# A change to a kernel

A Trainium2 kernel in raw Bass for eight cores. Each change is traced through the code before it is run; then its result is given, and at the end why.

## The inputs

From the reference program:

~~~python
kernel_name = 'mk_seq_postln_d1_jaxref_2048_860b9f'
def setup_inputs(seed: int = 0):
    np.random.seed(seed)
    _w = jnp.asarray
    def _L0_attn_setup():
        import jax, jax.numpy as jnp
        import numpy as np
        D_INNER = 2048
        D_STATE = 16
        DT_RANK = 128
        BATCH = 2
        SEQLEN = 2048
        key = jax.random.key(seed)
        ks = jax.random.split(key, 5)
        x = jax.random.normal(ks[0], (BATCH, SEQLEN, D_INNER), dtype=jnp.float32)
        x_proj_w = jax.random.normal(ks[1], (DT_RANK + 2 * D_STATE, D_INNER), dtype=jnp.float32) * (1.0 / np.sqrt(D_INNER))
        dt_proj_w = jax.random.normal(ks[2], (D_INNER, DT_RANK), dtype=jnp.float32) * (1.0 / np.sqrt(DT_RANK))
        dt_proj_b = jax.random.normal(ks[3], (D_INNER,), dtype=jnp.float32) * 0.1
        a_init = jnp.broadcast_to(jnp.arange(1, D_STATE + 1, dtype=jnp.float32)[None, :], (D_INNER, D_STATE))
        A_log = jnp.log(a_init)
        D_param = jnp.ones((D_INNER,), dtype=jnp.float32)
        return {'x': x, 'x_proj_w': x_proj_w, 'dt_proj_w': dt_proj_w, 'dt_proj_b': dt_proj_b, 'A_log': A_log, 'D_param': D_param}
    _L0_attn_in = _L0_attn_setup()
    def _L0_ffn_setup():
        import jax, jax.numpy as jnp
        import numpy as np
        EPS = 1e-07
        CURVATURE = 1.0
        MAX_NORM_RATIO = 0.99
        B, L, N, K = (4, 2048, 2048, 2048)
        def _ternary_init(key, n, k):
            rand = jax.random.normal(key, (n, k), dtype=jnp.float32)
            threshold = 0.5 * jnp.mean(jnp.abs(rand))
            return jnp.where(rand > threshold, 1.0, jnp.where(rand < -threshold, -1.0, 0.0)).astype(jnp.float32)
        key = jax.random.key(seed)
        kx, kw = jax.random.split(key)
        x = jax.random.normal(kx, (B, L, N), dtype=jnp.float32)
        weight = _ternary_init(kw, N, K)
        scale = jnp.full((K,), 1.0 / np.sqrt(N), dtype=jnp.float32)
        return {'x': x, 'weight': weight, 'scale': scale}
    _L0_ffn_in = _L0_ffn_setup()
    _d = {
        "L0_attn_x": _L0_attn_in["x"],
        "L0_attn_x_proj_w": _L0_attn_in["x_proj_w"],
        "L0_attn_dt_proj_w": _L0_attn_in["dt_proj_w"],
        "L0_attn_dt_proj_b": _L0_attn_in["dt_proj_b"],
        "L0_attn_A_log": _L0_attn_in["A_log"],
        "L0_attn_D_param": _L0_attn_in["D_param"],
        "L0_ffn_weight": _L0_ffn_in["weight"],
        "L0_ffn_scale": _L0_ffn_in["scale"],
    }
    _x0 = _d["L0_attn_x"]
    _d["L0_attn_x"] = jax.random.normal(jax.random.fold_in(jax.random.key(seed), 1), (8, 2048, 2048), dtype=_x0.dtype)
    del _x0
    return _d
~~~

## The kernel

This version passes the check below. Parts that the changes do not touch are left out, as marked.

~~~python
import numpy as np
import ml_dtypes
import concourse.bass as bass
import concourse.mybir as mybir
from concourse.bass_utils import run_bass_kernel_spmd
from contextlib import ExitStack
F32 = mybir.dt.float32
BF16 = mybir.dt.bfloat16
AF = mybir.ActivationFunctionType
ALU = mybir.AluOpType
L = 2048
DM = 2048
NST = 16
TL = 512
NCH = L // TL
NDT = DM // 128
NKT = 16
NTB = TL // 128
NP = NST // 2
# ... lines 20 to 26 stand in the diff
RD = 1.0 / DM
SEMS = (
    "const_in", "xpw_in", "dtw_in", "wc0", "wc1", "xq0", "xq1", "xq2",
    "xq3", "bct_in",
    "bc_scr", "ut0", "ut1", "ut2", "rt_in", "et0", "et1", "w0", "w1",
    "out_st", "memsets",
    "crep0", "crep2", "crep4", "crep6", "crep7", "ht0", "ht1", "ht2",
# ... lines 34 to 45 stand in the diff
NTP = len(TP)
LAST = NCH - 1
S_MEAN = 10
# ... lines 49 to 62 stand in the diff
S_XQ = (20, 30, 44, 74)
S_CAST = 4
# ... lines 65 to 70 left out
NR = 26
NG = 5
# ... lines 73 to 96 stand in the diff
    n = st - S_FFN
    return min(max(2 * n, 0, 4 + FFN_STEP * (n - 2)), NKT * (NDT + 1))
def kt_done(kt):
    return next(st for st in range(STEPS) if ffn_at(st) >= 17 * (kt + 1))
def partial_tiles():
    tiles = []
    for kt in range(NKT):
        st = P_FFN + sum(tiles) // P_STEP
        tiles.append(min((st - 16) // NP + 1, NDT - 2))
    return tiles
PART = partial_tiles()
def part_at(st):
# ... lines 109 to 114 stand in the diff
    return ("u_h", j + 1) if j < 2 else ("u", j - 1)
def gth(k):
    j, p = divmod(k, NP)
    return j * len(GP) + GP.index(p) + 1
class K:
    def build(s):
# ... lines 121 to 133 left out
        s.out_d = dr("out", [L, DM], F32, kind="ExternalOutput").ap()
        s.wbf_d = dr("wbf", [NKT, 128, NDT, 128], BF16, kind="Internal").ap()
        s.bcscr_d = dr("bcscr", [NP, 2 * TL], BF16, kind="Internal").ap()
        with ExitStack() as ctx:
            def sb(name, shape, dt):
                return ctx.enter_context(nc.sbuf_tensor(name, shape, dt))
# ... lines 140 to 146 left out
            s.c_scl = sb("c_scl", [128, NKT], F32)
            s.eye_b = sb("eye_b", [128, 128], BF16)
            s.avg_b = sb("avg_b", [128, 128], BF16)
            s.sel_b = sb("sel_b", [128, 1], BF16)
            s.cw_scl = sb("cw_scl", [128, 1], F32)
# ... lines 152 to 158 stand in the diff
            s.x_b = sb("x_b", [128, 24, TL], BF16)
            s.du_b = sb("du_b", [128, TL], BF16)
            s.bc32 = sb("bc32", [32, TL], BF16)
# ... lines 162 to 166 left out
            s.C_rep = sb("C_rep", [128, len(GP), 2, TL], BF16)
# ... lines 168 to 173 left out
            s.rT = sb("rT", [128, NTB, DM], BF16)
            s.w_sl = sb("w_sl", [128, 2, NDT, 128], BF16)
            s.e_k = sb("e_k", [128, 2, TL], BF16)
            s.eT = sb("eT", [128, NTB, DM], BF16)
            s.r2_b = sb("r2_b", [128, DM], F32)
# ... lines 179 to 181 left out
            s.r2_late = (s.r2_b[:], late_a[:, 0:DM], late_a[:, DM:2 * DM],
                         late_b[:, 0:DM])
            s.junk_late = late_b[:, DM:2 * DM]
            pa = ctx.enter_context(nc.psum_tensor("pa", [128, 2048], F32))
# ... lines 186 to 191 stand in the diff
            s.sem = {nm: ctx.enter_context(nc.semaphore(nm)) for nm in SEMS}
# ... lines 193 to 197 left out
            block.vector(s.vector_program)
# ... lines 199 to 206 stand in the diff
        if kt in (9, 10):
            f = s.c_xpw[:].rearrange("p d r -> p (d r)").bitcast(F32)
            return f[:, (kt - 9) * TL:(kt - 8) * TL]
        if kt in (12, 13):
            f = s.c_dtw[:].bitcast(F32)
            return f[:, (kt - 12) * TL:(kt - 11) * TL]
        q = s.part_x(kt)
        return s.x_b[:, q:q + 2, :].rearrange("p s t -> p (s t)").bitcast(F32)
# ... lines 215 to 217 left out
    def w_rest(s, kt):
        if kt % 4 >= 2:
            return s.w_sl[:, kt % 2, :, :]
# ... lines 221 to 233 stand in the diff
        for out, in_ in ((s.c_dtb, s.dtb_d), (s.c_A, s.alog_d),
                         (s.c_dp, s.dp_d), (s.c_scl, s.scl_d),
# ... lines 236 to 238 left out
        s.sync_ut(e, 0)
# ... lines 240 to 246 stand in the diff
                s.load_w(e, c * NKT + st - 2)
# ... lines 248 to 270 left out
            if 0 < c < NCH:
                s.sync_tokens(e, c - 1, st)
# ... lines 273 to 289 stand in the diff
        if off == 0 and 0 <= i < NDT:
            s.sync_rt(e, c, i)
        for kt in range(NKT):
            if st == kt_done(kt):
                n = c * NKT + kt
                e.wait_ge(S["e_ev"], n + 1)
                if kt == 0 and c > 0:
                    e.wait_ge(S["sq"], c * NTB)
                e.dma_start_transpose(
                    out=s.eT[:, :, kt * 128:(kt + 1) * 128],
                    in_=s.e_k[:, n % 2, :]
                ).then_inc(S["et1" if n % 2 else "et0"], 16)
    def sync_et_last(s, e, kt):
        S = s.sem
        n = LAST * NKT + kt
        e.wait_ge(S["e_ev_v"], kt + 1)
        if kt == 0:
            e.wait_ge(S["sq"], LAST * NTB)
        e.dma_start_transpose(
            out=s.eT[:, :, kt * 128:(kt + 1) * 128], in_=s.e_last(kt)
        ).then_inc(S["et1" if n % 2 else "et0"], 16)
# ... lines 311 to 323 stand in the diff
        k = j * NP + TP[w]
        e.wait_ge(S["scan"], k + 1)
# ... lines 326 to 332 left out
        S = s.sem
# ... lines 334 to 346 left out
        S = s.sem
# ... lines 348 to 356 left out
        S = s.sem
# ... lines 358 to 363 left out
    def sync_rt(s, e, c, i):
        S = s.sem
        e.wait_ge(S["r_ev"], c * NDT + i + 1)
        if i == 0 and c > 0:
            e.wait_ge(S["r2"], c * NTB)
        e.dma_start_transpose(
            out=s.rT[:, :, i * 128:(i + 1) * 128],
            in_=s.r_b[:, (c * NDT + i) % NR, :]).then_inc(S["rt_in"], 16)
    def load_w(s, e, g):
        S = s.sem
# ... lines 374 to 385 left out
    def load_w_rest(s, e, kt):
        S = s.sem
        n = PART[kt]
        if kt < 2:
            e.wait_ge(S["ffn_mm"], NCH * NKT)
            e.wait_ge(S["rt_in"], LAST * NDT * 16)
        elif kt < 4:
            e.wait_ge(S["part_mm"], NKT - 3 + kt)
        else:
# ... lines 395 to 401 stand in the diff
        for q in range(4):
# ... lines 403 to 408 left out
        for k in range(NK):
# ... lines 410 to 426 left out
            if c + 1 < NCH and st >= STEPS - NP:
                s.diag_b(e, c + 1, st - (STEPS - NP), S["diag"])
# ... lines 429 to 442 stand in the diff
            e.wait_ge(S["d_mm"], (c * 4 + q - 6) * 4 + 4)
# ... lines 444 to 449 left out
        S = s.sem
# ... lines 451 to 459 left out
        S = s.sem
# ... lines 461 to 469 left out
        S = s.sem
        c, st = divmod(k, STEPS)
# ... lines 472 to 482 left out
        S = s.sem
# ... lines 484 to 492 left out
    def diag_c(s, e, c, w):
        S = s.sem
# ... lines 495 to 497 left out
        e.tensor_tensor(
            s.diagC[:, w, :, :, :],
            s.eye_b[:].unsqueeze(1).unsqueeze(2).broadcast_to(
# ... lines 501 to 508 stand in the diff
            e.wait_ge(row, n_row(c, name))
        if st == S_VAR:
            e.wait_ge(S["mrow_ev"], c + 1)
            tt(t("m2"), t("mean"), t("mean"), ALU.mult).then_inc(row, 1)
            e.wait_ge(S["srr"], (c + 1) * NTB)
            ts(t("srd"), t("srr"), RD, None, ALU.mult).then_inc(row, 1)
            after("srd")
            tt(t("var"), t("srd"), t("m2"), ALU.subtract).then_inc(row, 1)
            after("var")
# ... lines 518 to 535 stand in the diff
            ts(t("a"), t("v"), EPS_F, None, ALU.add).then_inc(row, 1)
# ... lines 537 to 556 stand in the diff
        e.wait_ge(row, n_row(c, "nm", tb))
        tt(t("mm")[:, col], t("nm")[:, col], t("nm")[:, col], ALU.mult
           ).then_inc(row, 1)
        e.wait_ge(row, n_row(c, "mm", tb))
        tt(t("bq")[:, col], t("epse")[:, col], t("mm")[:, col],
           ALU.subtract).then_inc(row, 1)
    def gpsimd_r2(s, e, c, tb):
        S = s.sem
        t = s.t
        row = S["row"]
        col = slice(tb, tb + 1)
# ... lines 568 to 571 left out
        e.tensor_tensor(s.r2_b[:], s.eT[:, tb, :], s.rT[:, tb, :], ALU.add
                        ).then_inc(S["r2"], 1)
        e.tensor_scalar(t("nm0")[:, col], t("r2sum")[:, col], -RD, None,
                        ALU.mult).then_inc(row, 1)
# ... lines 576 to 582 stand in the diff
        col = slice(tb, tb + 1)
        e.wait_ge(S["nmr"], n_a2(LAST - 1, tb))
# ... lines 585 to 606 stand in the diff
        for dt in range(NDT):
# ... lines 608 to 652 left out
        S = s.sem
# ... lines 654 to 665 left out
        S = s.sem
# ... lines 667 to 680 left out
    def tensor_yt(s, e, k):
        S = s.sem
# ... lines 683 to 689 left out
        for tb in range(NTB):
            for n in range(2):
                mm = e.matmul(s.ps_y[:, tb * 128:(tb + 1) * 128],
# ... lines 693 to 697 left out
        S = s.sem
# ... lines 699 to 709 left out
        for tb in range(NTB):
# ... lines 711 to 723 left out
        S = s.sem
# ... lines 725 to 749 left out
    def tensor_ffn(s, e, k, c, st):
        S = s.sem
        if c == 0 and st >= S_SUM and (st - S_SUM) % SUM_GAP == 0:
            g = (st - S_SUM) // SUM_GAP
            if g < NKT:
# ... lines 755 to 757 left out
                for dt in range(NDT):
                    mm = e.matmul(s.ps_f(g)[:, 0:128], s.avg_b[:],
# ... lines 760 to 785 left out
    def mrow_mm(s, e):
        for tb in range(NTB):
            e.matmul(s.ps_m[:, tb:tb + 1],
                     s.mean_b[:, tb * 128:(tb + 1) * 128],
                     s.sel_b[:, 0:1], start=True, stop=True,
                     skip_group_check=True).then_inc(s.sem["mrow_mm"], 1)
    def tensor_part(s, e, st):
        S = s.sem
        for m in range(part_at(st), part_at(st + 1)):
# ... lines 795 to 805 left out
            mm = e.matmul(s.ps_f(kt), s.w_sl[:, g % 2, i, :],
# ... lines 807 to 811 left out
        S = s.sem
# ... lines 813 to 818 left out
    def tensor_rest(s, e):
        S = s.sem
# ... lines 821 to 824 left out
        e.wait_ge(S["mean_ev"], NCH)
# ... lines 826 to 848 stand in the diff
        act = e.activation
        e.wait_ge(S["const_in"], 80)
        act(s.c_A[:], s.c_A[:], AF.Exp).then_inc(S["a_exp"], 1)
# ... lines 852 to 860 left out
        e.wait_ge(S["a_neg"], 1)
# ... lines 862 to 868 stand in the diff
                s.scalar_dae(e, k + 2)
            if p == 1 and j + 2 < NJ:
# ... lines 871 to 887 left out
            if c == 0 and st >= S_SUM + 2 and (st - S_SUM - 2) % SUM_GAP == 0:
                g = (st - S_SUM - 2) // SUM_GAP
                if g < NKT:
                    e.wait_ge(S["ffn_mm"], g + 1)
                    act(s.cw[:, g, :], s.ps_f(g)[:, 0:128], AF.Copy,
                        scale=s.cw_scl[:, 0:1]).then_inc(S["chi_ev"], 1)
            for kt in range(NKT):
                if k == LAST * STEPS + part_done(kt):
                    s.scalar_part(e, kt)
# ... lines 897 to 902 stand in the diff
        if c > 0:
            e.wait_ge(S["bct_in"], c * 16)
            e.wait_ge(S["bc_scr"], c * 16)
        e.activation(s.bc32[:], s.ps_bc, AF.Copy).then_inc(S["bc_ev"], 1)
    def scalar_sp_exp(s, e, j, src):
        S = s.sem
# ... lines 909 to 916 left out
        S = s.sem
# ... lines 918 to 920 left out
    def scalar_dae(s, e, k):
        S = s.sem
# ... lines 923 to 928 left out
        e.activation(s.dae_x[:, k % 3, 0, :], s.delta[:, j % 3, :], AF.Exp,
                     scale=s.c_A[:, n:n + 1])
# ... lines 931 to 934 left out
        S = s.sem
# ... lines 936 to 949 left out
        S = s.sem
# ... lines 951 to 956 left out
    def scalar_r(s, e, j):
        S = s.sem
        e.wait_ge(S["d_mm"], j + 1)
        if j >= NR:
            old = (j - NR) // NDT
            e.wait_ge(S["ffn_mm"], (old + 2) * NKT)
            e.wait_ge(S["rt_in"], (old + 1) * NDT * 16)
        e.activation(s.r_b[:, j % NR, :], s.ps_y, AF.Copy
                     ).then_inc(S["r_ev"], 1)
    def scalar_part(s, e, kt):
        S = s.sem
        e.wait_ge(S["part_mm"], kt + 1)
        if kt < 4:
            e.wait_ge(S["d_mm"], LAST * NDT)
        elif kt in (9, 10):
            e.wait_ge(S["du_mm"], NCH * NDT)
            e.wait_ge(S["bc_mm"], NCH * NDT)
        elif kt in (12, 13):
            e.wait_ge(S["dpre_mm"], NJ)
        elif kt == 15:
            e.wait_ge(S["ut%d" % ((NJ - 2) % 3)], ((NJ - 2) // 3 + 1) * 16)
            e.wait_ge(S["ut%d" % ((NJ - 1) % 3)], ((NJ - 1) // 3 + 1) * 16)
        else:
# ... lines 980 to 985 stand in the diff
        t = s.t
# ... lines 987 to 1005 stand in the diff
                    e.wait_ge(S["et1" if n % 2 else "et0"], n // 2 * 16)
                act(s.e_k[:, n % 2, :], s.ps_f(n), AF.Copy,
                    scale=s.c_scl[:, kt:kt + 1]).then_inc(S["e_ev"], 1)
# ... lines 1009 to 1025 stand in the diff
                    e.wait_ge(S["srr"], (c + 1) * NTB)
                else:
                    e.wait_ge(S["see"], n)
                act(s.r2_b[:], s.eT[:, tb, :], AF.Square,
                    accum_out=t("see")[:, col]).then_inc(S["see"], 1)
        if st == S_VAR + 1:
            after_row("ve")
            act(t("lnve"), t("ve"), AF.Ln).then_inc(S["arow"], 1)
# ... lines 1034 to 1052 stand in the diff
            act(t("ro"), t("lo"), AF.Exp, scale=-1.0).then_inc(S["arow"], 1)
    def scalar_r2(s, e, k):
        S = s.sem
# ... lines 1056 to 1064 stand in the diff
                scale=t("ff")[:, tb:tb + 1],
                accum_out=t("r2sum")[:, tb:tb + 1]).then_inc(S["fe"], 1)
        if r2_at(k, 3):
            s.scalar_r2sq(e, *r2_at(k, 3))
        if r2_at(k, 4):
            c, tb = r2_at(k, 4)
            col = slice(tb, tb + 1)
# ... lines 1072 to 1074 left out
            act(t("lnq")[:, col], t("r2sq")[:, col], AF.Ln, scale=RD,
                bias=t("bq")[:, col]).then_inc(S["lnq"], 1)
            e.wait_ge(S["lnq"], n)
            act(t("rq")[:, col], t("lnq")[:, col], AF.Exp, scale=-0.5
                ).then_inc(S["rq"], 1)
            e.wait_ge(S["rq"], n)
# ... lines 1081 to 1100 stand in the diff
        S = s.sem
        e.memset(s.dae_x[:, :, 1, 0:1], 0.0).then_inc(S["zero_col"], 1)
        e.memset(s.avg_b[:], RD).then_inc(S["memsets"], 1)
# ... lines 1104 to 1116 left out
        for dt in range(NDT):
            e.tensor_scalar(s.c_diag[:, dt, :], s.eye_b[:],
                            s.c_D1[:, dt:dt + 1], None, ALU.mult
                            ).then_inc(S["diag_d"], 1)
        for j in range(2):
# ... lines 1122 to 1131 stand in the diff
                    e.wait_ge(S["chi_ev"], g + 1)
                    e.scalar_tensor_tensor(
                        s.cw[64:65, g, :], s.ps_f(g)[64:65, 0:128],
# ... lines 1135 to 1182 stand in the diff
        j, p = divmod(k, NP)
        if p % 4 == 0 and j > 0:
            e.wait_ge(S["st_ev"], min(j - 1, NJ - NDT - 1) * 2 + p // 4 + 1)
        if k >= NP and p in TP:
            e.wait_ge(S["ht%d" % TP.index(p)], j * 16)
        elif k >= NP:
            e.wait_ge(S["cmul"], gth(k - NP))
        e.wait_ge(S["dae"], k + 1)
        e.wait_ge(S["b_mm"], k + 1)
        if k == 0:
            e.wait_ge(S["zero_col"], 1)
        n = 2 * p
        init = s.state[:, j % NDT, n:n + 1] if c > 0 else 0.0
        e.tensor_tensor_scan(
            s.h[:, p, :, :].rearrange("p n t -> p (n t)"),
            s.dae_x[:, k % 3, :, :].rearrange("p n t -> p (n t)"),
            s.ps_b[:, k % 2, :, :].rearrange("p n t -> p (n t)"),
            init, ALU.mult, ALU.add).then_inc(S["scan"], 1)
# ... lines 1201 to 1236 left out
~~~

## The check

Each version is built for the chip and then run in the instruction-level simulator with its race detector on. The run must end, and the outputs must be finite and agree with the reference within bounds. A version can fail by a data race, a semaphore race, a deadlock, NaN or inf, wrong values, a read of memory that it has not written, or a refusal by the build. The simulator fills memory that was never written with NaN and refuses most reads of bytes that still belong to an earlier tile.

## Change 1, to the kernel above

~~~diff
--- before.py
+++ after.py
@@ -20,7 +20,6 @@
 STEPS = NDT * NP
 NK = NCH * STEPS
 NJ = NCH * NDT
-END = NK + STEPS
 EPS_LN = 1e-5
 EPS_F = 1e-7
 MAXN = 0.99
@@ -34,12 +33,12 @@
     "yt_mm", "bc_mm", "du_mm", "dpre_mm", "b_mm", "y_mm", "d_mm", "mean_mm",
     "mrow_mm", "ffn_mm",
     "a_exp", "d1_add", "d0", "a0", "carry", "zero_col", "bc_ev", "du_ev", "sp_exp", "sp_ln", "dae", "st_ev",
-    "r_ev", "mhi_ev", "mean_ev", "mrow_ev", "chi_ev", "cw_ev", "e_ev", "srr", "see", "see_v",
-    "arow", "fe", "sq", "lnq", "rq",
-    "nmr", "o_ev", "o_ev_v",
-    "a_neg", "diag_d", "diag_h", "diag", "diag_c", "scan", "row", "row_t", "r2", "r2_t",
+    "r_ev", "mhi_ev", "mean_ev", "mrow_ev", "chi_ev", "cw_ev", "e_ev", "srr", "see",
+    "arow", "fe", "sq", "lnq", "rq", "se_mm", "sq_l", "arow_l", "t_a", "t_p",
+    "nmr", "o_ev", "o_ev_v", "cr_l",
+    "a_neg", "diag_d", "diag_h", "diag", "diag_c", "scan", "row", "row_t", "r2",
     "cmul", "u_h", "u",
-    "part_mm", "part_ev", "wr0", "wr1", "wr2", "wr3", "e_ev_v", "o_ev_p",
+    "part_mm", "part_ev", "wr0", "wr1", "wp0", "wp1", "wp2", "wp3", "e_ev_v", "o_ev_p",
 )
 TP = (1, 3, 5)
 GP = (0, 2, 4, 6, 7)
@@ -49,14 +48,14 @@
 S_MROW = 18
 S_FFN = 13
 S_RT = 13
-S_SRR = ((48, 52, 56, 60), (52, 54, 56, 60))
+S_SRR = (48, 52, 56, 60)
 S_VAR = 62
-S_SEE = ((71, 74, 77, 80), (74, 76, 78, 80))
-S_V2 = (82, 83)
-RT_LAST = (119, 119, 120, 120, 121, 121, 123, 123, 125, 125, 127, 127, 128,
+S_SEE = (71, 74, 77, 80)
+S_V2 = 82
+RT_LAST = (120, 121, 121, 123, 123, 125, 125, 127, 127, 127, 127, 127, 128,
            128, 129, 136)
 S_WR = 100
-S_R2 = ((89, 98, 107, 116), (90, 91, 92, 93))
+S_R2 = (89, 98, 107, 116)
 FFN_STEP = 5
 S_BC = 90
 S_DU = 106
@@ -73,24 +72,29 @@
 ROWS = ("m2", "srd", "var", "ve", "epse", "v2r", "v2", "num", "a", "w1", "d",
         "f1", "o", "om", "f2", "ff")
 PER_TB = ("nm0", "nm", "mm", "bq")
-PER_TB_LAST = ("nm", "mm", "bq")
+ROWS_LAST = ("m2", "srd", "var", "ve", "epse", "rs2", "sb", "sums", "v2r",
+             "v2", "num", "a", "d", "rd", "f1", "o", "om", "ro", "f2", "ff",
+             "ffe", "ffs", "mean2", "two", "mm", "q1", "q", "arg", "nmr",
+             "c1")
+AROWS_LAST = ("lv", "v", "w", "lnq", "rq")
+PIECES = ((0, 8), (8, 13), (13, 16))
+NPC = len(PIECES)
 AROWS = ("lnve", "rs2", "lv", "v", "w", "ld", "rd", "lo", "ro")
 def n_row(c, name, tb=None):
-    per = PER_TB if c < LAST else PER_TB_LAST
-    base = c * (len(ROWS) + NTB * len(PER_TB)) if c < LAST else 0
+    base = c * (len(ROWS) + NTB * len(PER_TB))
     if tb is None:
         return base + ROWS.index(name) + 1
-    return base + len(ROWS) + tb * len(per) + per.index(name) + 1
+    return base + len(ROWS) + tb * len(PER_TB) + PER_TB.index(name) + 1
+def n_last(name):
+    return ROWS_LAST.index(name) + 1
 def n_arow(c, name):
     return c * len(AROWS) + AROWS.index(name) + 1
 def n_a2(c, tb):
     return c * NTB + tb + 1
-def r2_step(c, tb):
-    return S_R2[c == LAST][tb]
 def r2_at(k, after):
-    for c in range(NCH):
+    for c in range(LAST):
         for tb in range(NTB):
-            if (c + 1) * STEPS + r2_step(c, tb) + after == k:
+            if (c + 1) * STEPS + S_R2[tb] + after == k:
                 return c, tb
     return None
 def ffn_at(st):
@@ -109,6 +113,10 @@
     return min(max(P_STEP * (st - P_FFN), 0), sum(PART))
 def part_done(kt):
     return P_FFN - (-sum(PART[:kt + 1]) // P_STEP)
+def rest_in(kt):
+    if kt < 2:
+        return "wr%d" % kt, 16
+    return "wp%d" % (kt % 4), (kt + 2) // 4 * 16
 def mean_last(dt):
     return max(107 + dt, NP * dt + 17)
 def tile_u(j):
@@ -152,7 +160,9 @@
             s.state = sb("state", [128, NDT, NST], BF16)
             s.cw = sb("cw", [128, NKT, 128], BF16)
             s.mean_b = sb("mean_b", [128, TL], BF16)
-            s.tok = sb("tok", [128, 37, NTB], F32)
+            s.tok = sb("tok", [128, 44, NTB], F32)
+            s.acc = sb("acc", [128, 2, NTB, NPC], F32)
+            s.sums = sb("sums", [128, 2, NTB], F32)
             s.d0_f = sb("d0_f", [128, 1], F32)
             s.a0_f = sb("a0_f", [128, NP], F32)
             s.carry = sb("carry", [128, 3, NP], BF16)
@@ -186,6 +196,10 @@
             pb = ctx.enter_context(nc.psum_tensor("pb", [128, 2048], F32))
             s.ps_b = pa[:].rearrange("p (k n t) -> p k n t", k=2, n=2)
             s.ps_y = pb[:, 0:512]
+            s.ps_late = lambda kt: (
+                pb[:, 512 + kt % 6 * 512:1024 + kt % 6 * 512] if kt % 6 < 2
+                else pa[:, (kt % 6 - 2) * 512:(kt % 6 - 1) * 512])
+            s.ps_se = pb[:, 0:NTB]
             s.ps_f = lambda g: pb[:, 512 + g % 2 * 512:1024 + g % 2 * 512]
             s.ps_m = pb[:, 1536:2048]
             s.ps_bc = pb[0:32, 1536:2048]
@@ -199,8 +213,6 @@
         return nc
     def x_slot(s, j):
         return s.x_b[:, j % 24, :]
-    def r2(s, c, tb):
-        return s.r2_late[tb] if c == LAST else s.r2_b[:]
     def part(s, kt):
         if kt == 15:
             return s.u_b[:].rearrange("p s t -> p (s t)").bitcast(F32)
@@ -221,13 +233,15 @@
         q = 12 + 4 * (kt % 4)
         return s.r_b[:, q:q + 4, :].rearrange("p s (d k) -> p (s d) k", k=128)
     def e_last(s, kt):
-        return s.g[:, kt % NG, kt // NG % 2, :]
+        if kt < 2 * NG:
+            return s.g[:, kt % NG, kt // NG, :]
+        return s.C_rep[:, kt % NG, kt // NG % 2, :]
     def t(s, name):
         names = ("mean", "srr", "see", "r2sum", "r2sq", "lnq", "rq", "nmr",
                  "nm", "mm", "bq", "m2", "var", "ve", "epse", "lnve", "rs2",
                  "v2r", "v2", "lv", "v", "w", "num", "a", "d", "ld", "rd",
                  "f1", "o", "om", "lo", "ro", "f2", "ff", "srd", "w1",
-                 "nm0")
+                 "nm0", "sb", "ffe", "ffs", "mean2", "two", "arg", "c1")
         return s.tok[:, names.index(name), :]
     def sync_program(s, e):
         S = s.sem
@@ -240,7 +254,7 @@
         s.sync_ut(e, 1)
         for p in GP:
             s.sync_crep(e, 0, p)
-        for k in range(END):
+        for k in range(NK):
             c, st = divmod(k, STEPS)
             j, p = divmod(k, NP)
             if 0 < c < NCH and st in (2, 3):
@@ -273,17 +287,24 @@
             for i in range(NDT):
                 if k == LAST * STEPS + RT_LAST[i]:
                     s.sync_rt(e, LAST, i)
-            if c == NCH and st == 0:
-                s.load_w_rest(e, 2)
-                s.load_w_rest(e, 3)
-            if c == NCH and st == S_FFN:
-                for kt in range(NKT):
-                    s.sync_et_last(e, kt)
-                    if kt + 4 < NKT:
-                        s.load_w_rest(e, kt + 4)
-            if r2_at(k, 6):
+            if r2_at(k, 6) and c < LAST:
                 s.sync_out(e, *r2_at(k, 6))
-        e.wait_ge(S["out_st"], NCH * NTB * 16)
+            if r2_at(k, 9) and c == LAST:
+                s.sync_out(e, *r2_at(k, 9))
+        for i in range(NDT):
+            if LAST * STEPS + RT_LAST[i] >= NK:
+                s.sync_rt(e, LAST, i)
+        for kt in range(NKT):
+            s.sync_et_last(e, kt)
+        for i in range(2 * NTB):
+            tb, half = divmod(i, 2)
+            row = LAST * TL + tb * 128
+            col = slice(half * DM // 2, (half + 1) * DM // 2)
+            e.wait_ge(S["o_ev_v"], i + 1)
+            e.dma_start(out=s.out_d[row:row + 128, col],
+                        in_=s.r2_late[tb][:, col]
+                        ).then_inc(S["out_st"], 16)
+        e.wait_ge(S["out_st"], (LAST * NTB + 2 * NTB) * 16)
     def sync_tokens(s, e, c, st):
         S = s.sem
         i, off = divmod(st - S_RT, 2)
@@ -311,13 +332,11 @@
     def sync_out(s, e, c, tb):
         S = s.sem
         row = c * TL + tb * 128
-        if c == LAST and tb >= 2:
-            e.wait_ge(S["o_ev_v"], tb - 1)
-        elif c == LAST - 1:
+        if c == LAST - 1:
             e.wait_ge(S["o_ev_p"], tb + 1)
         else:
-            e.wait_ge(S["o_ev"], (c if c < LAST else c - 1) * NTB + tb + 1)
-        e.dma_start(out=s.out_d[row:row + 128, :], in_=s.r2(c, tb)
+            e.wait_ge(S["o_ev"], c * NTB + tb + 1)
+        e.dma_start(out=s.out_d[row:row + 128, :], in_=s.r2_b[:]
                     ).then_inc(S["out_st"], 16)
     def sync_ht(s, e, j, w):
         S = s.sem
@@ -395,7 +414,7 @@
             e.wait_ge(S["ffn_mm"], NCH * NKT + kt - 3)
         e.dma_start(out=s.w_rest(kt)[:, n:NDT, :],
                     in_=s.wbf_d[kt, :, n:NDT, :]
-                    ).then_inc(S["wr%d" % (kt % 4)], 16)
+                    ).then_inc(S[rest_in(kt)[0]], 16)
     def gpsimd_program(s, e):
         S = s.sem
         e.dma_start(out=s.c_xpw[:], in_=s.xpw_d).then_inc(S["xpw_in"], 16)
@@ -429,14 +448,18 @@
             if 1 <= c < NCH and st + 1 in TP:
                 s.diag_c(e, c, TP.index(st + 1))
             if 1 <= c <= LAST:
-                s.token_values(e, c - 1, st, S["row"])
+                s.token_values(e, c - 1, st)
             hit = r2_at(k, 1)
-            if hit and hit[0] < LAST:
+            if hit:
                 s.gpsimd_r2(e, *hit)
             hit = r2_at(k, 5)
             if hit and hit[0] == LAST - 1:
                 s.gpsimd_norm(e, hit[1])
         s.gpsimd_cmul(e, NK - 1)
+        for kt in range(2, NKT):
+            s.load_w_rest(e, kt)
+        for tb in (1, 3):
+            s.norm_r(e, tb, S["t_p"])
     def gpsimd_x(s, e, c, q):
         S = s.sem
         if c * 4 + q >= 6:
@@ -501,8 +524,9 @@
                 [128, NTB, 2, 128]),
             s.bcT[:, :, n:n + 2].unsqueeze(3).broadcast_to(
                 [128, NTB, 2, 128]), ALU.mult).then_inc(S["diag_c"], 1)
-    def token_values(s, e, c, st, row):
-        S = s.sem
+    def token_values(s, e, c, st):
+        S = s.sem
+        row = S["row"]
         t = s.t
         tt, ts = e.tensor_tensor, e.tensor_scalar
         def after(name):
@@ -518,18 +542,14 @@
             ts(t("ve"), t("var"), EPS_LN, None, ALU.add).then_inc(row, 1)
             after("ve")
             ts(t("epse"), t("ve"), EPS_LN, None, ALU.mult).then_inc(row, 1)
-        if st == S_V2[c == LAST]:
-            if c == LAST:
-                e.wait_ge(S["see"], c * NTB + 2)
-                e.wait_ge(S["see_v"], 2)
-            else:
-                e.wait_ge(S["see"], (c + 1) * NTB)
+        if st == S_V2:
+            e.wait_ge(S["see"], (c + 1) * NTB)
             e.wait_ge(S["arow"], n_arow(c, "rs2"))
             tt(t("v2r"), t("see"), t("rs2"), ALU.mult).then_inc(row, 1)
             after("v2r")
             ts(t("v2"), t("v2r"), EPS_F * EPS_F, None, ALU.max
                ).then_inc(row, 1)
-        if st == S_V2[c == LAST] + 2:
+        if st == S_V2 + 2:
             e.wait_ge(S["arow"], n_arow(c, "w"))
             ts(t("num"), t("w"), -1.0, 1.0, ALU.mult, ALU.add
                ).then_inc(row, 1)
@@ -537,20 +557,21 @@
             ts(t("w1"), t("w"), 1.0, None, ALU.add).then_inc(row, 1)
             after("w1")
             tt(t("d"), t("w1"), t("a"), ALU.mult).then_inc(row, 1)
-        if st == S_V2[c == LAST] + 4:
+        if st == S_V2 + 4:
             e.wait_ge(S["arow"], n_arow(c, "rd"))
             tt(t("f1"), t("num"), t("rd"), ALU.mult).then_inc(row, 1)
             after("f1")
             tt(t("o"), t("f1"), t("v"), ALU.mult).then_inc(row, 1)
             after("o")
             ts(t("om"), t("o"), EPS_F, None, ALU.max).then_inc(row, 1)
-        if st == S_V2[c == LAST] + 6:
+        if st == S_V2 + 6:
             e.wait_ge(S["arow"], n_arow(c, "ro"))
             ts(t("f2"), t("ro"), MAXN, 1.0, ALU.mult, ALU.min
                ).then_inc(row, 1)
             after("f2")
             tt(t("ff"), t("f1"), t("f2"), ALU.mult).then_inc(row, 1)
-    def token_mean(s, e, c, tb, row):
+    def token_mean(s, e, c, tb):
+        row = s.sem["row"]
         t = s.t
         tt = e.tensor_tensor
         col = slice(tb, tb + 1)
@@ -576,7 +597,7 @@
         e.wait_ge(row, n_row(c, "nm0", tb))
         e.tensor_tensor(t("nm")[:, col], t("nm0")[:, col],
                         t("mean")[:, col], ALU.subtract).then_inc(row, 1)
-        s.token_mean(e, c, tb, row)
+        s.token_mean(e, c, tb)
     def gpsimd_norm(s, e, tb):
         S = s.sem
         t = s.t
@@ -585,22 +606,21 @@
         e.tensor_scalar(s.r2_b[:], s.r2_b[:], t("rq")[:, col],
                         t("nmr")[:, col], ALU.mult, ALU.add
                         ).then_inc(S["o_ev_p"], 1)
-    def vector_r2(s, e, tb):
-        S = s.sem
-        t = s.t
-        row = S["row_t"]
+    def norm_r(s, e, tb, done):
+        S = s.sem
         col = slice(tb, tb + 1)
-        if tb == 0:
-            e.wait_ge(row, n_row(LAST, "ff"))
-            e.wait_ge(S["out_st"], LAST * NTB * 16)
-        e.scalar_tensor_tensor(
-            s.r2(LAST, tb), s.eT[:, tb, :], t("ff")[:, col], s.rT[:, tb, :],
-            ALU.mult, ALU.add, accum_out=t("r2sum")[:, col]
-        ).then_inc(S["r2_t"], 1)
-        e.wait_ge(S["r2_t"], tb + 1)
-        e.tensor_scalar(t("nm")[:, col], t("r2sum")[:, col], -RD, None,
-                        ALU.mult).then_inc(row, 1)
-        s.token_mean(e, LAST, tb, row)
+        scale, bias = s.t("rq")[:, col], s.t("nmr")[:, col]
+        e.wait_ge(S["rt_in"], NJ * 16)
+        e.wait_ge(S["row_t"], n_last("nmr"))
+        for half in range(2):
+            cols = slice(half * DM // 2, (half + 1) * DM // 2)
+            out, r = s.r2_late[tb][:, cols], s.rT[:, tb, cols]
+            if tb % 2 == 0:
+                e.activation(out, r, AF.Identity, scale=scale, bias=bias
+                             ).then_inc(done, 1)
+            else:
+                e.tensor_scalar(out, r, scale, bias, ALU.mult, ALU.add
+                                ).then_inc(done, 1)
     def tensor_program(s, e):
         S = s.sem
         e.wait_ge(S["xpw_in"], 16)
@@ -826,23 +846,34 @@
         s.ffn_mean(e, 0)
         s.ffn_mean(e, 1)
         s.mrow_mm(e)
+        e.wait_ge(S["scan"], NK)
         for kt in range(2, NKT):
             s.ffn_rest(e, kt, PART[kt], NDT)
             s.ffn_mean(e, kt)
+        e.wait_ge(S["mrow_ev"], NCH)
+        for tb in range(NTB):
+            for kt in range(NKT):
+                if tb == 0:
+                    e.wait_ge(S["e_ev_v"], kt + 1)
+                mm = e.matmul(s.ps_se[:, tb:tb + 1],
+                              s.e_last(kt)[:, tb * 128:(tb + 1) * 128],
+                              s.avg_b[:, 0:1], start=(kt == 0),
+                              stop=(kt == NKT - 1), skip_group_check=True)
+        mm.then_inc(S["se_mm"], 1)
     def ffn_rest(s, e, kt, first, end):
         S = s.sem
         if first == PART[kt]:
             if kt < 2:
                 e.wait_ge(S["part_ev"], NKT - 1 + kt)
-            else:
-                e.wait_ge(S["e_ev_v"], kt - 1)
-            e.wait_ge(S["wr%d" % (kt % 4)], (kt // 4 + 1) * 16)
+            elif kt >= 6:
+                e.wait_ge(S["e_ev_v"], kt - 5)
+            e.wait_ge(S[rest_in(kt)[0]], rest_in(kt)[1])
         for dt in range(first, end):
-            e.matmul(s.ps_f(kt), s.w_rest(kt)[:, dt, :],
+            e.matmul(s.ps_late(kt), s.w_rest(kt)[:, dt, :],
                      s.r_b[:, (LAST * NDT + dt) % NR, :],
                      start=(dt == PART[kt]), stop=False)
     def ffn_mean(s, e, kt):
-        e.matmul(s.ps_f(kt), s.cw[:, kt, :], s.mean_b[:], start=False,
+        e.matmul(s.ps_late(kt), s.cw[:, kt, :], s.mean_b[:], start=False,
                  stop=True).then_inc(s.sem["ffn_mm"], 1)
     def scalar_program(s, e):
         S = s.sem
@@ -862,7 +893,7 @@
         e.wait_ge(S["memsets"], 8)
         s.scalar_dae(e, 0)
         s.scalar_dae(e, 1)
-        for k in range(END):
+        for k in range(NK):
             c, st = divmod(k, STEPS)
             j, p = divmod(k, NP)
             if k + 2 < NK:
@@ -897,6 +928,52 @@
             if c > 0:
                 s.scalar_tokens(e, c - 1, st)
             s.scalar_r2(e, k)
+        s.scalar_last(e)
+    def scalar_last(s, e):
+        S = s.sem
+        act = e.activation
+        t = s.t
+        for kt in range(NKT):
+            if LAST * STEPS + part_done(kt) >= NK:
+                s.scalar_part(e, kt)
+        s.scalar_r(e, NJ - 1)
+        s.scalar_mean(e, LAST)
+        s.scalar_mrow(e, LAST)
+        for tb in range(NTB):
+            s.scalar_srr(e, LAST, tb)
+        for pc, (first, end) in enumerate(PIECES):
+            s.wait_pieces(e, end)
+            for tb in range(NTB):
+                n = pc * NTB + tb
+                if pc == 0 and tb == 0:
+                    e.wait_ge(S["srr"], NCH * NTB)
+                if n >= 2:
+                    e.wait_ge(S["sq_l"], n - 1)
+                act(s.r2_b[:, tb % 2 * 1024:tb % 2 * 1024
+                           + (end - first) * 128],
+                    s.eT[:, tb, first * 128:end * 128], AF.Square,
+                    accum_out=s.acc[:, 0, tb, pc:pc + 1]
+                    ).then_inc(S["sq_l"], 1)
+        def after(name):
+            e.wait_ge(S["arow_l"], AROWS_LAST.index(name) + 1)
+        e.wait_ge(S["row_t"], n_last("v2"))
+        act(t("lv"), t("v2"), AF.Ln).then_inc(S["arow_l"], 1)
+        after("lv")
+        act(t("v"), t("lv"), AF.Exp, scale=0.5).then_inc(S["arow_l"], 1)
+        after("v")
+        act(t("w"), t("v"), AF.Exp, scale=-2.0).then_inc(S["arow_l"], 1)
+        e.wait_ge(S["row_t"], n_last("arg"))
+        act(t("lnq"), t("arg"), AF.Ln).then_inc(S["arow_l"], 1)
+        after("lnq")
+        act(t("rq"), t("lnq"), AF.Exp, scale=-0.5).then_inc(S["arow_l"], 1)
+        after("rq")
+        s.norm_r(e, 0, S["t_a"])
+        s.norm_r(e, 2, S["t_a"])
+    def wait_pieces(s, e, end):
+        S = s.sem
+        n = LAST * NKT + end
+        e.wait_ge(S["et0"], (n + 1) // 2 * 16)
+        e.wait_ge(S["et1"], n // 2 * 16)
     def scalar_bc(s, e, c):
         S = s.sem
         e.wait_ge(S["bc_mm"], (c + 1) * NDT)
@@ -980,6 +1057,29 @@
             e.wait_ge(S["d_mm"], LAST * NDT + s.part_x(kt) + 2)
         e.activation(s.part(kt), s.ps_f(kt), AF.Copy,
                      scale=s.c_scl[:, kt:kt + 1]).then_inc(S["part_ev"], 1)
+    def scalar_mean(s, e, c):
+        S = s.sem
+        e.wait_ge(S["mean_mm"], (c + 1) * NDT)
+        e.wait_ge(S["ffn_mm"], (c + 1) * NKT)
+        e.activation(s.mean_b[:], s.ps_m, AF.Copy).then_inc(S["mhi_ev"], 1)
+    def scalar_mrow(s, e, c):
+        S = s.sem
+        e.wait_ge(S["mrow_mm"], (c + 1) * NTB)
+        if c > 0:
+            e.wait_ge(S["row"], n_row(c - 1, "var"))
+        e.activation(s.t("mean"), s.ps_m[:, 0:NTB], AF.Copy
+                     ).then_inc(S["mrow_ev"], 1)
+    def scalar_srr(s, e, c, tb):
+        S = s.sem
+        if tb == 0:
+            e.wait_ge(S["rt_in"], (c + 1) * NDT * 16)
+            if c > 0:
+                e.wait_ge(S["out_st"], c * NTB * 16)
+                e.wait_ge(S["row"], n_row(c - 1, "var"))
+        else:
+            e.wait_ge(S["srr"], c * NTB + tb)
+        e.activation(s.r2_b[:], s.rT[:, tb, :], AF.Square,
+                     accum_out=s.t("srr")[:, tb:tb + 1]).then_inc(S["srr"], 1)
     def scalar_tokens(s, e, c, st):
         S = s.sem
         act = e.activation
@@ -987,19 +1087,13 @@
         def after(name):
             e.wait_ge(S["arow"], n_arow(c, name))
         def after_row(name, tb=None):
-            e.wait_ge(S["row" if c < LAST else "row_t"], n_row(c, name, tb))
+            e.wait_ge(S["row"], n_row(c, name, tb))
         if st == S_MEAN + 4:
-            e.wait_ge(S["mean_mm"], (c + 1) * NDT)
-            e.wait_ge(S["ffn_mm"], (c + 1) * NKT)
-            act(s.mean_b[:], s.ps_m, AF.Copy).then_inc(S["mhi_ev"], 1)
+            s.scalar_mean(e, c)
         if st == S_MROW + 1:
-            e.wait_ge(S["mrow_mm"], (c + 1) * NTB)
-            if c > 0:
-                e.wait_ge(S["row"], n_row(c - 1, "var"))
-            act(t("mean"), s.ps_m[:, 0:NTB], AF.Copy
-                ).then_inc(S["mrow_ev"], 1)
+            s.scalar_mrow(e, c)
         for kt in range(NKT):
-            if c < LAST and st == kt_done(kt):
+            if st == kt_done(kt):
                 n = c * NKT + kt
                 e.wait_ge(S["ffn_mm"], n + NKT + 1)
                 if n >= 2:
@@ -1009,17 +1103,9 @@
         for tb in range(NTB):
             col = slice(tb, tb + 1)
             n = c * NTB + tb
-            if st == S_SRR[c == LAST][tb]:
-                if tb == 0:
-                    e.wait_ge(S["rt_in"], (c + 1) * NDT * 16)
-                    if c > 0:
-                        e.wait_ge(S["out_st"], c * NTB * 16)
-                        e.wait_ge(S["row"], n_row(c - 1, "var"))
-                else:
-                    e.wait_ge(S["srr"], n)
-                act(s.r2_b[:], s.rT[:, tb, :], AF.Square,
-                    accum_out=t("srr")[:, col]).then_inc(S["srr"], 1)
-            if st == S_SEE[c == LAST][tb] and not (c == LAST and tb >= 2):
+            if st == S_SRR[tb]:
+                s.scalar_srr(e, c, tb)
+            if st == S_SEE[tb]:
                 if tb == 0:
                     e.wait_ge(S["et0"], (c + 1) * NKT // 2 * 16)
                     e.wait_ge(S["et1"], (c + 1) * NKT // 2 * 16)
@@ -1034,19 +1120,19 @@
             after("lnve")
             act(t("rs2"), t("lnve"), AF.Exp, scale=-1.0
                 ).then_inc(S["arow"], 1)
-        if st == S_V2[c == LAST] + 1:
+        if st == S_V2 + 1:
             after_row("v2")
             act(t("lv"), t("v2"), AF.Ln).then_inc(S["arow"], 1)
             after("lv")
             act(t("v"), t("lv"), AF.Exp, scale=0.5).then_inc(S["arow"], 1)
             after("v")
             act(t("w"), t("v"), AF.Exp, scale=-2.0).then_inc(S["arow"], 1)
-        if st == S_V2[c == LAST] + 3:
+        if st == S_V2 + 3:
             after_row("d")
             act(t("ld"), t("d"), AF.Ln).then_inc(S["arow"], 1)
             after("ld")
             act(t("rd"), t("ld"), AF.Exp, scale=-1.0).then_inc(S["arow"], 1)
-        if st == S_V2[c == LAST] + 5:
+        if st == S_V2 + 5:
             after_row("om")
             act(t("lo"), t("om"), AF.Ln).then_inc(S["arow"], 1)
             after("lo")
@@ -1056,9 +1142,9 @@
         act = e.activation
         t = s.t
         def after_row(c, name, tb=None):
-            e.wait_ge(S["row" if c < LAST else "row_t"], n_row(c, name, tb))
+            e.wait_ge(S["row"], n_row(c, name, tb))
         hit = r2_at(k, 0)
-        if hit and hit[0] < LAST:
+        if hit:
             c, tb = hit
             after_row(c, "ff")
             act(s.eT[:, tb, :], s.eT[:, tb, :], AF.Copy,
@@ -1081,20 +1167,17 @@
             act(t("nmr")[:, col], t("nm")[:, col], AF.Copy,
                 scale=t("rq")[:, col]).then_inc(S["nmr"], 1)
         hit = r2_at(k, 5)
-        if hit and hit[0] != LAST - 1 and not (hit[0] == LAST and hit[1] >= 2):
+        if hit and hit[0] < LAST - 1:
             c, tb = hit
             col = slice(tb, tb + 1)
             e.wait_ge(S["nmr"], n_a2(c, tb))
-            act(s.r2(c, tb), s.r2(c, tb), AF.Identity,
+            act(s.r2_b[:], s.r2_b[:], AF.Identity,
                 scale=t("rq")[:, col], bias=t("nmr")[:, col]
                 ).then_inc(S["o_ev"], 1)
     def scalar_r2sq(s, e, c, tb):
         S = s.sem
-        if c < LAST:
-            e.wait_ge(S["r2"], c * NTB + tb + 1)
-        else:
-            e.wait_ge(S["r2_t"], tb + 1)
-        e.activation(s.eT[:, tb, :], s.r2(c, tb), AF.Square,
+        e.wait_ge(S["r2"], c * NTB + tb + 1)
+        e.activation(s.eT[:, tb, :], s.r2_b[:], AF.Square,
                      accum_out=s.t("r2sq")[:, tb:tb + 1]
                      ).then_inc(S["sq"], 1)
     def vector_program(s, e):
@@ -1122,10 +1205,9 @@
             s.tile_u(e, j, S["u_h"])
         for p in range(NH):
             s.diag_b(e, 0, p, S["diag_h"])
-        for k in range(END):
+        for k in range(NK):
             c, st = divmod(k, STEPS)
-            if k < NK:
-                s.vector_scan(e, k)
+            s.vector_scan(e, k)
             if c == 0 and st >= S_SUM + 3 and (st - S_SUM - 3) % SUM_GAP == 0:
                 g = (st - S_SUM - 3) // SUM_GAP
                 if g < NKT:
@@ -1135,48 +1217,139 @@
                         -float(DM), s.cw[64:65, g, :], ALU.mult,
                         ALU.subtract).then_inc(S["cw_ev"], 1)
             if c > 0 and st == S_MEAN + 5:
-                e.wait_ge(S["mhi_ev"], c)
-                e.tensor_tensor(s.mean_b[32:33, :], s.ps_m[32:33, :],
-                                s.mean_b[32:33, :], ALU.subtract
-                                ).then_inc(S["mean_ev"], 1)
-            if c == NCH:
-                s.vector_last(e, st)
-    def vector_last(s, e, st):
+                s.vector_mean(e, c)
+        s.vector_last(e)
+    def vector_mean(s, e, c):
+        S = s.sem
+        e.wait_ge(S["mhi_ev"], c)
+        e.tensor_tensor(s.mean_b[32:33, :], s.ps_m[32:33, :],
+                        s.mean_b[32:33, :], ALU.subtract
+                        ).then_inc(S["mean_ev"], 1)
+    def vector_last(s, e):
+        S = s.sem
+        s.vector_mean(e, NCH)
+        for kt in range(NKT):
+            e.wait_ge(S["ffn_mm"], NCH * NKT + kt + 1)
+            e.wait_ge(S["part_ev"], kt + 1)
+            e.scalar_tensor_tensor(
+                s.e_last(kt), s.ps_late(kt), s.c_scl[:, kt:kt + 1],
+                s.part(kt), ALU.mult, ALU.add).then_inc(S["e_ev_v"], 1)
+            if kt == 9:
+                s.last_variance(e)
+            if kt >= 11 and kt < 15:
+                s.cross(e, 0, kt - 11)
+        for pc in (1, 2):
+            for tb in range(NTB):
+                s.cross(e, pc, tb)
+        s.last_scale(e)
+        s.last_norm(e)
+        for i in range(2 * NTB):
+            tb, half = divmod(i, 2)
+            cols = slice(half * DM // 2, (half + 1) * DM // 2)
+            e.wait_ge(S["t_p" if tb % 2 else "t_a"], tb // 2 * 2 + half + 1)
+            e.wait_ge(S["row_t"], n_last("c1"))
+            e.scalar_tensor_tensor(
+                s.r2_late[tb][:, cols], s.eT[:, tb, cols],
+                s.t("c1")[:, tb:tb + 1], s.r2_late[tb][:, cols],
+                ALU.mult, ALU.add).then_inc(S["o_ev_v"], 1)
+    def cross(s, e, pc, tb):
+        S = s.sem
+        first, end = PIECES[pc]
+        n = pc * NTB + tb
+        if tb == 0:
+            s.wait_pieces(e, end)
+            e.wait_ge(S["rt_in"], NJ * 16)
+        if n >= 2:
+            e.wait_ge(S["cr_l"], n - 1)
+        e.scalar_tensor_tensor(
+            s.junk_late[:, tb % 2 * 1024:tb % 2 * 1024 + (end - first) * 128],
+            s.eT[:, tb, first * 128:end * 128], 1.0,
+            s.rT[:, tb, first * 128:end * 128], ALU.mult, ALU.mult,
+            accum_out=s.acc[:, 1, tb, pc:pc + 1]).then_inc(S["cr_l"], 1)
+    def last_variance(s, e):
         S = s.sem
         t = s.t
-        if st == S_FFN + 6:
-            for kt in range(NKT):
-                e.wait_ge(S["ffn_mm"], NCH * NKT + kt + 1)
-                e.wait_ge(S["part_ev"], kt + 1)
-                if kt >= 2 * NG:
-                    old = LAST * NKT + kt - 2 * NG
-                    e.wait_ge(S["et1" if old % 2 else "et0"],
-                              (old // 2 + 1) * 16)
-                e.scalar_tensor_tensor(
-                    s.e_last(kt), s.ps_f(kt), s.c_scl[:, kt:kt + 1],
-                    s.part(kt), ALU.mult, ALU.add).then_inc(S["e_ev_v"], 1)
-        for tb in (2, 3):
-            if st == S_SEE[1][tb]:
-                if tb == 2:
-                    e.wait_ge(S["et0"], NCH * NKT // 2 * 16)
-                    e.wait_ge(S["et1"], NCH * NKT // 2 * 16)
-                else:
-                    e.wait_ge(S["see_v"], 1)
-                e.scalar_tensor_tensor(
-                    s.junk_late, s.eT[:, tb, :], 1.0, s.eT[:, tb, :],
-                    ALU.mult, ALU.mult, accum_out=t("see")[:, tb:tb + 1]
-                ).then_inc(S["see_v"], 1)
-        s.token_values(e, LAST, st, S["row_t"])
-        hit = r2_at(NK + st, 2)
-        if hit and hit[0] == LAST:
-            s.vector_r2(e, hit[1])
-        for tb in (2, 3):
-            if st == r2_step(LAST, tb) + 5:
-                col = slice(tb, tb + 1)
-                e.wait_ge(S["nmr"], n_a2(LAST, tb))
-                e.tensor_scalar(s.r2(LAST, tb), s.r2(LAST, tb),
-                                t("rq")[:, col], t("nmr")[:, col],
-                                ALU.mult, ALU.add).then_inc(S["o_ev_v"], 1)
+        row = S["row_t"]
+        e.wait_ge(S["mrow_ev"], NCH)
+        e.tensor_tensor(t("m2"), t("mean"), t("mean"), ALU.mult
+                        ).then_inc(row, 1)
+        e.wait_ge(S["srr"], NCH * NTB)
+        e.tensor_scalar(t("srd"), t("srr"), RD, None, ALU.mult
+                        ).then_inc(row, 1)
+        e.wait_ge(row, n_last("srd"))
+        e.tensor_tensor(t("var"), t("srd"), t("m2"), ALU.subtract
+                        ).then_inc(row, 1)
+        e.wait_ge(row, n_last("var"))
+        e.tensor_scalar(t("ve"), t("var"), EPS_LN, None, ALU.add
+                        ).then_inc(row, 1)
+        e.wait_ge(row, n_last("ve"))
+        e.tensor_scalar(t("epse"), t("ve"), EPS_LN, None, ALU.mult
+                        ).then_inc(row, 1)
+        e.reciprocal(t("rs2"), t("ve")).then_inc(row, 1)
+        e.wait_ge(row, n_last("epse"))
+        e.tensor_tensor(t("sb"), t("srd"), t("epse"), ALU.add
+                        ).then_inc(row, 1)
+    def last_scale(s, e):
+        S = s.sem
+        t = s.t
+        row = S["row_t"]
+        ts, tt = e.tensor_scalar, e.tensor_tensor
+        e.wait_ge(S["sq_l"], NPC * NTB)
+        e.wait_ge(S["cr_l"], NPC * NTB)
+        e.tensor_reduce(s.sums[:].rearrange("p s b -> p (s b)"),
+                        s.acc[:].rearrange("p s b q -> p (s b) q"),
+                        mybir.AxisListType.X, ALU.add).then_inc(row, 1)
+        e.wait_ge(row, n_last("sums"))
+        tt(t("v2r"), s.sums[:, 0, :], t("rs2"), ALU.mult).then_inc(row, 1)
+        e.wait_ge(row, n_last("v2r"))
+        ts(t("v2"), t("v2r"), EPS_F * EPS_F, None, ALU.max).then_inc(row, 1)
+        e.wait_ge(S["arow_l"], AROWS_LAST.index("w") + 1)
+        ts(t("num"), t("w"), -1.0, 1.0, ALU.mult, ALU.add).then_inc(row, 1)
+        ts(t("a"), t("v"), EPS_F, None, ALU.add).then_inc(row, 1)
+        e.wait_ge(row, n_last("a"))
+        e.scalar_tensor_tensor(t("d"), t("w"), 1.0, t("a"), ALU.add,
+                               ALU.mult).then_inc(row, 1)
+        e.wait_ge(row, n_last("d"))
+        e.reciprocal(t("rd"), t("d")).then_inc(row, 1)
+        e.wait_ge(row, n_last("rd"))
+        tt(t("f1"), t("num"), t("rd"), ALU.mult).then_inc(row, 1)
+        e.wait_ge(row, n_last("f1"))
+        tt(t("o"), t("f1"), t("v"), ALU.mult).then_inc(row, 1)
+        e.wait_ge(row, n_last("o"))
+        ts(t("om"), t("o"), EPS_F, None, ALU.max).then_inc(row, 1)
+        e.wait_ge(row, n_last("om"))
+        e.reciprocal(t("ro"), t("om")).then_inc(row, 1)
+        e.wait_ge(row, n_last("ro"))
+        ts(t("f2"), t("ro"), MAXN, 1.0, ALU.mult, ALU.min).then_inc(row, 1)
+        e.wait_ge(row, n_last("f2"))
+        tt(t("ff"), t("f1"), t("f2"), ALU.mult).then_inc(row, 1)
+    def last_norm(s, e):
+        S = s.sem
+        t = s.t
+        row = S["row_t"]
+        tt, stt = e.tensor_tensor, e.scalar_tensor_tensor
+        e.wait_ge(S["se_mm"], 1)
+        e.wait_ge(row, n_last("ff"))
+        tt(t("ffe"), s.ps_se, t("ff"), ALU.mult).then_inc(row, 1)
+        tt(t("ffs"), s.sums[:, 0, :], t("ff"), ALU.mult).then_inc(row, 1)
+        e.wait_ge(row, n_last("ffe"))
+        tt(t("mean2"), t("ffe"), t("mean"), ALU.add).then_inc(row, 1)
+        e.wait_ge(row, n_last("ffs"))
+        stt(t("two"), s.sums[:, 1, :], 2.0, t("ffs"), ALU.mult, ALU.add
+            ).then_inc(row, 1)
+        e.wait_ge(row, n_last("mean2"))
+        tt(t("mm"), t("mean2"), t("mean2"), ALU.mult).then_inc(row, 1)
+        e.wait_ge(row, n_last("two"))
+        tt(t("v2r"), t("two"), t("ff"), ALU.mult).then_inc(row, 1)
+        e.wait_ge(row, n_last("q1"))
+        stt(t("v2"), t("v2r"), RD, t("sb"), ALU.mult, ALU.add
+            ).then_inc(row, 1)
+        e.wait_ge(row, n_last("q"))
+        tt(t("arg"), t("v2"), t("mm"), ALU.subtract).then_inc(row, 1)
+        e.wait_ge(S["arow_l"], AROWS_LAST.index("rq") + 1)
+        stt(t("nmr"), t("mean2"), -1.0, t("rq"), ALU.mult, ALU.mult
+            ).then_inc(row, 1)
+        tt(t("c1"), t("ff"), t("rq"), ALU.mult).then_inc(row, 1)
     def vector_scan(s, e, k):
         S = s.sem
         c = k // STEPS
~~~

### Trace

1. The hunks, in order.
- `END` goes; the loops run to `NK` = 512.
- `SEMS`: `see_v`, `r2_t`, `wr2`, `wr3` go; `se_mm`, `sq_l`, `arow_l`, `t_a`, `t_p`, `cr_l`, `wp0`..`wp3` come.
- Step constants are flattened; `RT_LAST` is retimed.
- `ROWS_LAST`, `AROWS_LAST`, `PIECES`, `n_last`; `r2_at` covers c < 3.
- `rest_in` names the weight semaphore.
- `tok` grows to 44 rows; new `acc`, `sums`.
- `ps_late`: pb banks 1, 2, then pa banks 0..3; `ps_se` = `pb[:, 0:4]`.
- `e_last` uses `g` for kt < 10, `C_rep` above.
- Sync: new tail (rt, eT, eight half stores); `sync_out` at offset 9 in chunk 3.
- GpSimd: `load_w_rest` 2..15, then `norm_r` 1, 3.
- TensorE: `scan` wait, six-bank rotation, `ps_se` matmuls.
- ScalarE: `scalar_last` and helpers.
- VectorE: `vector_last`, `cross`, `last_variance`, `last_scale`, `last_norm`.

2. Weight semaphores. The waits by kt: 2 wp2 16, 3 wp3 16, 4 wp0 16, 5 wp1 16, 6 wp2 32, 8 wp0 32, 15 wp3 64. Each equals the number of loads on that semaphore so far. Can a later load fill an earlier count? Load 6 waits `ffn_mm >= 64+3`, the increment of `ffn_mean(2)`, which follows TensorE's wait on wp2 16. One load is in flight per semaphore. A cycle? Load kt needs `ffn_mean(kt-4)`, which needs only earlier loads.

3. The `w_rest` slots for kt%4 < 2 are `r_b` 12..15 and 16..19. The last chunk's r tiles are (48+dt)%26 = 22..25, 0..11, disjoint. Loads 2 and 3 keep their `part_mm` waits (15, 16), whichever queue issues them.

4. `ps_late` rotation. kt 0, 1 are pb banks 1, 2, the same as `ps_f`, behind `part_ev >= 15+kt`. kt 2..5 are pa banks, last read by the scan; `e.wait_ge(S["scan"], NK)` stands before them. kt 6 reuses bank 1 after `e_ev_v >= 1`; kt 15 reuses pa bank 1 of kt 9 after `e_ev_v >= 10`. VectorE reads bank kt after `ffn_mm >= 65+kt`. Each bank has one engine at a time.

5. `ps_se` lies in bank 0, read earlier by `scalar_r(63)`. TensorE waits `mrow_ev >= 4`, incremented by a later ScalarE instruction in `scalar_last`; ScalarE's queue is strict FIFO and the two are separated by waits on `mean_mm` and `mrow_mm`, whose producers are partly left out. Four groups share the bank in sequence. By the Trainium skill, "PSUM — Partial Sum Buffer", a first matmul clears bits and not data, so finished columns survive. Column tb holds the sum over k of e times 1/2048, the mean of e. VectorE reads it after `se_mm >= 1`, attached to the final matmul.

6. `e_last`. kt 0..4 give `g[:,0..4,0]`, 5..9 `g[:,0..4,1]`, 10..14 `C_rep[:,0..4,0]`, 15 `C_rep[:,0,1]`: sixteen distinct slots, so the removed `et` wait for reuse has nothing left to guard. `C_rep` was last read by `gpsimd_cmul(511)`. The chain: that cmul feeds tile 63's r (lines left out), `scalar_r(63)`, then the matmuls behind `ffn_mm >= 75`.

7. eT transposes with no slot wait. Before, kt >= 10 waited on `et`; now `sync_et_last` waits only `e_ev_v >= kt+1`. `wait_pieces(8)`: n = 56, `et0 >= 448`, `et1 >= 448`. Chunks 0..2 give 24 transposes each, 384; four more give 448, meant as kt 0, 2, 4, 6 and 1, 3, 5, 7. `wait_pieces(13)`: n = 61, `et0 >= 496` (kt 0..12 even, seven), `et1 >= 480` (kt 1..11 odd, six). `wait_pieces(16)`: 512 both, the totals. The arithmetic is right.

8. Are 448, 480 and 496 met only by the intended DMAs? The Sync loop is `for kt in range(NKT): s.sync_et_last(e, kt)`; inside, the waits are `e_ev_v` and, for kt 0, `sq`. Sync issues kt 8 on `et0` once `e_ev_v >= 9`, without waiting for kt 6. VectorE produces `e_ev_v` 9, 10, 11, 12 without an `et` wait: its first is in `cross(0, 0)` after kt 11. So kt 8 and kt 10 on `et0`, kt 9 and kt 11 on `et1`, can be in flight with kt 6 and kt 7 when VectorE waits for 448. The Trainium skill, "DMA: Bandwidth & Descriptors", states that completion is not FIFO per issuing engine, and that with two DMAs in flight on one semaphore the later one's increments can fill the count of the earlier. 448 can be reached with kt 6 unfinished.

9. Did the version before have such a wait? The removed one, for kt = 10: old = 48, `et0 >= 400`, while kt 8 could be issued on `et0` unordered with it. That was also an intermediate count with a later DMA possibly in flight, and it passed. It guarded only an overwrite of the transpose's source `g`. This weakens step 8 as a certain report of a semaphore race, but does not order anything: the new waits guard reads of the destination. How the detector credits such a count is not printed. The hazard stands as possible.

10. `sync_out` at offset 9. Chunk 2 stores at steps 98, 107, 116, 125 of chunk 3; tb 3 at 125 < 128 is issued. `r2_b` is next written by `gpsimd_r2` at 99, 108, 117, behind waits left out. `out_st` totals 12 + 8 stores = 320, matching the last wait. `scalar_srr(3, 0)` waits 192, before any tail store, as these need `srr`.

11. `rt_in`. `RT_LAST` values 128, 128, 129, 136 go to the tail, i = 12..15; the total is 64·16 = 1024, the count waited by `cross`, `norm_r`, `scalar_srr`. Tile 11 at step 127 needs `r_ev` 60, long past.

12. Junk outputs. Squares alternate halves of `r2_b`, with `sq_l >= n-1`; the first waits `srr >= 16`; the second, tb 1, is issued behind that same wait. Widths 1024, 640, 384 fit. `norm_r(0)` overwrites `r2_b` after `nmr`, which follows `sq_l >= 12`. `junk_late` and `r2_late[1..3]` alias tensors in lines left out; the first `cross` now runs at kt 11, while TensorE still works. If `late_b` aliases a live buffer this races; not decidable here.

13. `row_t` counts. `last_variance` 7, `last_scale` 13 (sums to ff = 20), `last_norm` 10 ending at c1 = 30, in `ROWS_LAST` order. `rs2` (6) is covered by the wait on `sums` (8). `v2` is rewritten after `arow_l >= 3`. `acc`: all 24 cells are written before the reduce. `t` has 44 names.

14. Values. The variance is srd + ff(2·cross + ff·see)/D − mean2², plus `epse`; the output is r·rq + nmr + e·ff·rq. `mean2` = mean + ff·mean(e), `nmr` = −mean2·rq, agreeing with `nm = nm0 − mean`. GpSimd's `norm_r` touches SBUF only. `t_a`, `t_p` waits 1, 2, 3, 4 match.

15. Stale reads of `tok`. `last_variance` overwrites `m2`, `ve`, `epse`; chunk 2's GpSimd reads end by `bq` at step 117. The chain runs through `scalar_r2`'s row waits, then `srr` and `mrow_ev`. `nmr` and `rq` are read by `gpsimd_norm` until step 121, ordered by `out_st >= 192`.

16. Weighing. Counts, banks and values close. The open fault is step 8: partial counts on `et0` and `et1` with later transposes unordered against them, guarding reads of `eT`. Step 9 lowers its certainty, yet the removed slot wait was the only throttle, and no printed line orders kt 8 after the wait for 448. The forecast is a semaphore race at `wait_pieces`; a pass is the next likeliest.

Verdict before the run: it fails with a semaphore race (chance of passing: 45 in 100).

### Result

The version failed with a semaphore race.

~~~text
SemaphoreRace: SP (I-1339) increments semaphore 115:et0 from 448 to 464 and is not ordered after Activation (I-16408)'s wait for it >= 448, which can be met by SP (I-1323) (incremented it to 400), SP (I-1327) (incremented it to 416), SP (I-1331) (incremented it to 432), SP (I-1335) (incremented it to 448) and also by SP (I-1327) (incremented it to 416), SP (I-1331) (incremented it to 432), SP (I-1335) (incremented it to 448) and this update: on hardware the wait may pass after either.
~~~

## Trying a fix

Step 8 found it: `I-1339` is kt 8, raising `et0` to 464; `I-1323` to `I-1335` are kt 0, 2, 4, 6, counted by `wait_pieces(8)`. Sync must await those before kt 8, and likewise before kt 9, 13 and 14, the first uncounted transposes at each piece boundary.

~~~diff
--- before.py
+++ after.py
@@ -327,4 +327,6 @@
         if kt == 0:
             e.wait_ge(S["sq"], LAST * NTB)
+        if any(kt in (end, end + 1) for _, end in PIECES):
+            e.wait_ge(S["et1" if n % 2 else "et0"], n // 2 * 16)
         e.dma_start_transpose(
             out=s.eT[:, :, kt * 128:(kt + 1) * 128], in_=s.e_last(kt)
~~~

The new waits are `et0` 448 before kt 8, `et1` 448 before kt 9, `et1` 480 before kt 13 and `et0` 496 before kt 14, exactly the partial counts of `wait_pieces`. Each uncounted increment then follows the counted ones. Sync awaits only transposes it has already issued, so no cycle arises. The main risk is a hidden data race: `cross` writes `junk_late` from kt 11, and the tensor behind it is not printed. Chance of passing: 71 in 100.

The patched version passed the check.

The run confirms that these waits clear the semaphore race and that no second fault shows in the check; the patched version was not run on a chip. The patch cures the fault: kt 8, 9, 13 and 14 now follow the counted transposes. It gives up their overlap with earlier transposes on the same semaphore. "Sync must await those" is too strong: uncounted increments ordered after both engines' waits would also be safe.

## Why change 1 failed

The Trainium skill, "DMA: Bandwidth & Descriptors", gives the rule: completion is not FIFO per issuing engine, and a later DMA's increments can fill an earlier one's count. A chip could read stale `eT` columns into `acc` (not run). In the earlier passing kernel the tail's reads of `eT` waited for the totals, 512 each; in chunks 0..2 `n // 2 * 16` before each `e_k` write keeps one transpose in flight per semaphore.

The trace in hindsight. Steps 7 and 8 decided it; 448, 496, 480 and 512 recount correctly. Step 8 followed VectorE's wait in `cross`, while the message names ScalarE's wait for the same 448.

Step 16's "the removed slot wait was the only throttle" misleads: the slot wait began at kt 10, so it never held kt 8. The `ffn_mm` waits of the removed `load_w_rest` calls held nothing either, since `load_w_rest(kt + 4)` waited for `NCH * NKT + kt + 1`, which VectorE had already waited for before it raised `e_ev_v` to kt + 1.

The result settles step 9's doubt for the new waits: the detector reports this partial count. The old partial waits from 400 up guarded only the source `g`; the printed code does not show why the detector accepted them. Step 12's `late_b` doubt concerns lines that the patched version keeps, and the simulator accepted them. Steps 5, 6, 10 and 12 rested on left-out lines; step 11's "long past" was a guess.

To carry over. Check each wait on a shared DMA semaphore, for instance where a change starts reading a DMA destination piece by piece: its count is safe if it is the semaphore's final value, or if every later DMA on that semaphore is ordered after the wait or after the increments that the wait counted.
